# A change to a kernel

A Trainium2 kernel in raw Bass. Each change is traced through the code before it is run; then its result is given, and at the end why.

## The inputs

From the reference program:

~~~python
kernel_name = 'mk_adj_resnorm_d1_adj_r2_b3974e'
_drawn_inputs = setup_inputs
def setup_inputs(seed: int=0):
    np.random.seed(seed)
    _w = jnp.asarray
    def _rec_inputs():
        import jax
        import jax.numpy as jnp
        _gk = jax.random.key(seed)
        x = -0.0002928 + 1 * jax.random.normal(jax.random.fold_in(_gk, 1), (2048, 512), jnp.float32)
        _w = (1.0 + jnp.arange(2048, dtype=jnp.float32)) ** (-0.5)
        _w = _w / _w.mean()
        _pij = jnp.clip(0.00195312 * _w[:, None] * _w[None, :], 0.0, 1.0)
        _a = jax.random.uniform(jax.random.fold_in(_gk, 2), (2048, 2048)) < _pij
        _af = _a.astype(jnp.float32)
        adj = _af
        return (x, adj)
    x, adj = _rec_inputs()
    def _L0_gnn_setup():
        import jax, jax.numpy as jnp
        import numpy as np
        N = 2048
        D_IN = 512
        H = 16
        DH = D_IN // H
        ALPHA = 0.2
        MASK_VAL = -65500.0
        key = jax.random.key(seed)
        ks = jax.random.split(key, 7)
        x = jax.random.normal(ks[0], (N, D_IN), dtype=jnp.float32)
        adj = jax.random.randint(ks[1], (N, N), 0, 2).astype(jnp.float32)
        s = 1.0 / np.sqrt(D_IN)
        W_seq = jax.random.normal(ks[2], (D_IN, D_IN), dtype=jnp.float32) * s
        a1 = jax.random.normal(ks[3], (DH,), dtype=jnp.float32) / np.sqrt(DH)
        a2 = jax.random.normal(ks[4], (DH,), dtype=jnp.float32) / np.sqrt(DH)
        W_out = jax.random.normal(ks[5], (D_IN, D_IN), dtype=jnp.float32) * s
        b_out = jax.random.normal(ks[6], (D_IN,), dtype=jnp.float32) * 0.01
        return {'x': x, 'adj': adj, 'W_seq': W_seq, 'a1': a1, 'a2': a2, 'W_out': W_out, 'b_out': b_out}
    _L0_gnn_all = _L0_gnn_setup()
    _L0_gnn_in = {k: v for k, v in _L0_gnn_all.items() if k in ('W_seq', 'a1', 'a2', 'W_out', 'b_out')}
    del _L0_gnn_all
    return {'x': x, 'adj': adj, 'L0_gnn_W_seq': _L0_gnn_in['W_seq'], 'L0_gnn_a1': _L0_gnn_in['a1'], 'L0_gnn_a2': _L0_gnn_in['a2'], 'L0_gnn_W_out': _L0_gnn_in['W_out'], 'L0_gnn_b_out': _L0_gnn_in['b_out']}
def setup_inputs(seed=0):
    import zlib
    import numpy as np
    out = dict(_drawn_inputs(seed))
    spreads = {}
    factors = {'L0_gnn_b_out': 7.183}
    for name, (base, spread) in spreads.items():
        noise = np.random.default_rng([zlib.crc32(name.encode()), seed]).standard_normal(out[name].shape)
        drawn = base * np.exp(spread * noise) if base else spread * noise
        out[name] = jnp.asarray(drawn.astype(out[name].dtype))
    for name, factor in factors.items():
        out[name] = (out[name] * factor).astype(out[name].dtype)
    return out
~~~

## The kernel

This version passes the check below. Parts that the changes do not touch are left out, as marked.

~~~python
from contextlib import ExitStack
import concourse.bass as bass
from concourse import mybir
F32 = mybir.dt.float32
F16 = mybir.dt.float16
U32 = mybir.dt.uint32
I8 = mybir.dt.int8
F8 = mybir.dt.float8e4
ALU = mybir.AluOpType
ACT = mybir.ActivationFunctionType
AX = mybir.AxisListType
P = 128
N, D, H, DH = 2048, 512, 16, 32
NT = N // P
KT = D // P
SLOPE = 0.2
EPS = 1e-5
HW = DH + 1
VW = 2 * HW
LO = (2.0 ** 11, 1.0)
TOP = 2.0 ** 13
TINY = 2.0 ** -100
EXPONENT = 0x7F800000
EDGE = 56.0
RING = NT
GRP = 4
GROUPS = H // GRP
ITB = 3
BANKS = -(-NT // ITB)
FULL = NT // ITB * ITB
BY_PE, BY_VECTOR = (1, 3), (0, 2)
XS, STAGE, TURNED = 6, 4, 8
FOUR, SIX, EIGHT = (4, 5, 10, 11), (2, 3, 6, 7, 12, 13), (2, 3, 6, 7, 10, 11, 14, 15)
DVE_TILES = ((4, 5, 6, 7, 10, 11, 14, 15),) + (SIX,) * (H - 4) + (EIGHT, SIX, FOUR)
MID, MID_AT = (2,) * H, 7
ROUNDS = (4, 4, 4, 4, 4, 4, 4, 4, 4, 4, 4, 4, 5, 5, 6, 0)
SPLITS = ((), (4,), (5,), (6,), (7,), (8,), (9,), (10,), (11,), (12,), (13,), (14,), (15,), (), (), ())
HALF = H // 2
CAST_AT = {1: (0,), 2: (1,), 4: (2,), 6: (3,), 7: (4,), 9: (5,), 11: (6,), 13: (7,), 14: (8,)}
FIX_AT = {1: (0,), 3: (1,), 5: (2,), 6: (3,), 8: (4,), 10: (5,), 12: (6,), 14: (7,)}
EARLY, MORE = 12, 4
FIRST, THIRD, SECOND, LATE, WHOLE = (slice(a * N // 4, b * N // 4) for a, b in ((0, 2), (2, 3), (2, 4), (3, 4), (0, 4)))
COMPARE_EARLY = {9: (0, 1), 11: (2, 3)}
COMPARE_MORE = {12: (0, 1), 13: (2, 3)}
FIRST_AT, ROUND_AT = {9: (0, 1), 15: (2,)}, {15: (0, 1)}
MAX_AT = {(2, 9): 0, (2, 13): 1, (3, 5): 2, (3, 9): 3}
SUMS_AT = (None,) + (4,) * (H - 1)
VALUES_AT, HIGH_AT, LOW_AT = 1, 6, 9
BEHIND_AT = (None, (6, 8)) + (range(6, NT),) * (H - 3) + ((5, 6, 8, 9),)
FINISH_AT = (11, 12, 13)
THREE_AT = (9, 11, 15)
LAST = 4
def round_range(h):
    first = sum(ROUNDS[:h])
    return range(first, first + ROUNDS[h])
def dve_count(h, jt):
    return sum(len(DVE_TILES[k]) for k in range(h)) + sum(j in DVE_TILES[h] for j in range(jt + 1))
def act_count(h, jt):
    return NT * h + jt + 1 - dve_count(h, jt)
def gat_kernel(nc, x, adj, W_seq, a1, a2, W_out, b_out, out):
    with ExitStack() as ctx:
        def sb(name, shape, dt):
            return ctx.enter_context(nc.sbuf_tensor(name, shape, dt))
        def sem(name):
            return ctx.enter_context(nc.semaphore(name))
        adj8 = sb("adj8", [P, NT // 2, 2 * N], I8)
        Vp = sb("Vp", [P, H, NT, 2, VW], F16)
        acc = sb("acc", [P, NT, H * HW], F32)
        abc = sb("abc", [P, 2, N], F32)
        tring = sb("tring", [P, RING, N], I8)
        low = sb("low", [P, NT, VW], F32)
        cab = sb("cab", [P, GRP, NT, VW], F32)
        ab = sb("ab", [P, NT, 2 * H], F32)
        Es = sb("Es", [P, NT, 2, H], F32)
        xp = sb("xp", [P, NT, 2, HW], F32)
        vsc = sb("vsc", [P, H], F32)
        seq = acc[:].rearrange("p t (h c) -> p t h c", c=HW)
        rows = abc[:].rearrange("p r n -> p (r n)")
        xs = rows[:, 0:XS * D].rearrange("p (r n) -> p r n", r=XS)
        aT = rows[:, 0:4 * P]
        half = D // 2
        WC = half + 2 * H
        flat = Vp[:].rearrange("p h t s c -> p (h t s c)")
        HV = NT * 2 * VW
        stage = flat[:, 4 * HV:4 * HV + 2 * STAGE * N].bitcast(F32).rearrange("p (r n) -> p r n", r=STAGE)
        Wx = flat[:, 4 * HV + 2 * STAGE * N:].bitcast(F32)[:, 0:2 * KT * WC].rearrange("p (k s c) -> p k s c", k=KT, s=2)
        peaks = flat[:, 10 * HV:10 * HV + 2 * P * HALF].bitcast(F32)
        early = flat[:, 14 * HV + 256:15 * HV].bitcast(F32)
        misc = early[:, NT * H:]
        MC = H + HALF
        ones, mx, mx2, mcol = misc[:, 0:P], misc[:, 128:128 + MC], misc[:, 160:160 + HALF], misc[:, 192:193]
        Mb, vinv = misc[:, 196:196 + H], misc[:, 228:228 + H]
        idf = misc[:, 372:372 + P]
        ones16 = ones.bitcast(F16)
        mxc = misc[:, 244:244 + 4 * MC].rearrange("p (c k) -> p c k", c=4)
        mxd = early[:, 0:4 * HALF].rearrange("p (c k) -> p c k", c=4)
        deg = flat[:, 15 * HV + P:15 * HV + P + 8].bitcast(F32)
        noedge = flat[:, 15 * HV + P + 8:15 * HV + P + 16].bitcast(I8)
        E = flat[:, 15 * HV + 2 * P:15 * HV + 2 * P + 4 * NT * H].bitcast(F32).rearrange("p (t s h) -> p t s h", t=NT, s=2)
        spare = cab[:].rearrange("p g t c -> p (g t c)")
        a_row = spare[0:1, 0:2 * P].rearrange("p (r c) -> p r c", r=2)
        a_block, own_rows = (spare[:, 2 * P + 8 * k:2 * P + 8 * (k + 1)].rearrange("p (r h) -> p r h", r=2) for k in range(2))
        row0 = spare[:, 2048:2048 + N]
        WT = spare[:, 1024:1024 + 2 * D].rearrange("p (k n) -> p k n", k=2)
        a12 = adj8[:, 0, 0:8 * DH].bitcast(F32)
        masks = tring[:].rearrange("p (q r) n -> p q (r n)", r=2)
        edge_bytes, mask_bytes = (t.rearrange("p q (n s) -> p q n s", s=2) for t in (adj8[:], masks))
        wtmp = [acc[:, (2 + r) * KT:(3 + r) * KT, 0:D].rearrange("p k (h d) -> p k h d", h=H) for r in range(2)]
        Wo_sb = abc[:, 1, :].rearrange("p (k n) -> p k n", k=KT)
        free = flat.bitcast(F32)
        def pair(k):
            return free[:, 2 * k * D:2 * (k + 1) * D].rearrange("p (r n) -> p r n", r=2)
        xr, hT, zt, et, yt, ot = (pair(k) for k in range(6))
        HID = 4
        hid = free[:, 18 * D:(18 + HID) * D].rearrange("p (r n) -> p r n", r=HID)
        bout = free[:, 14 * D:15 * D]
        rden = free[:, 15 * D:15 * D + NT * H].rearrange("p (t h) -> p t h", t=NT)
        stats = free[:, 16 * D + 32:16 * D + 56].rearrange("p (r c) -> p r c", r=2)
        mv = free[:, 16 * D + 12:16 * D + 16].rearrange("p (r c) -> p r c", r=2)
        rstd = free[:, 16 * D + 16:16 * D + 18]
        shift = free[:, 16 * D + 20:16 * D + 22]
        idl = free[:, 17 * D:17 * D + P]
        mhalf = free[:, 16 * D + 18:16 * D + 19]
        sums = ctx.enter_context(nc.psum_tensor("sums", [P, BANKS, 512], F32))
        bank = [sums[:, k, :] for k in range(BANKS)]
        bank += [ctx.enter_context(nc.psum_tensor(f"bank{k}", [P, 512], F32))[:] for k in range(BANKS, 8)]
        row0_bank = (bank[6], bank[7], bank[6], bank[7])
        Mps = bank[6][:, 2 * P:2 * P + MC]
        scratch = nc.dram_tensor("a_rows", [H, N], F32, kind="Internal")
        scratch2 = nc.dram_tensor("maxima", [1, P * HALF], F32, kind="Internal")
        w_loaded, a12_loaded = [sem(f"w_loaded{k}") for k in range(KT)], sem("a12_loaded")
        a12_spread, a12_copied = sem("a12_spread"), sem("a12_copied")
        a_spread, block_set, block_ready = sem("a_spread"), sem("block_set"), sem("block_ready")
        w_turned, w_copied, wa_made, wa_copied = sem("w_turned"), sem("w_copied"), sem("wa_made"), sem("wa_copied")
        x_loaded = [sem(f"x_loaded{r}") for r in range(XS)]
        adj_loaded = [sem(f"adj_loaded{r}") for r in range(STAGE)]
        ident0, ident, ident_l = sem("ident0"), sem("ident"), sem("ident_l")
        wa_prod, wa_ready = [sem("wa_prod1"), sem("wa_prod2")], sem("wa_ready")
        x_turned, x_copied, seq_made, ab_copied, seq_copied, seq2_made, seq2_copied = (
            sem(s) for s in ("x_turned", "x_copied", "seq_made", "ab_copied", "seq_copied", "seq2_made", "seq2_copied"))
        adj_cast, noedge_set, adj_fixed = (sem(s) for s in ("adj_cast", "noedge_set", "adj_fixed"))
        adj_turned = [sem(f"adj_turned{r}") for r in range(TURNED)]
        above_first, t_first = sem("above_first"), sem("t_first")
        a_turned, a_copied, row0_spread, row0_copied = (sem(s) for s in ("a_turned", "a_copied", "row0_spread", "row0_copied"))
        a_stored = [sem(f"a_stored{t}") for t in range(4)]
        mx2_part, mx2_ready, mx2_stored, peaks_loaded, peak_made = (
            sem(s) for s in ("mx2_part", "mx2_ready", "mx2_stored", "peaks_loaded", "peak_made"))
        ones_set, mx_part, mx_ready, mx_turned, mcol_ready, mx_spread, Mb_ready = (
            sem(s) for s in ("ones_set", "mx_part", "mx_ready", "mx_turned", "mcol_ready", "mx_spread", "Mb_ready"))
        e_in, e_out, r_sum, r_in, r_out = (sem(s) for s in ("e_in", "e_out", "r_sum", "r_in", "r_out"))
        vsc_step, scales_set, e_scaled = sem("vsc_step"), sem("scales_set"), sem("e_scaled")
        xp_made, high_made, v_ready = sem("xp_made"), sem("high_made"), sem("v_ready")
        abc_loaded = [sem("abc_loaded0"), sem("abc_loaded1")]
        above, u_ready, t_ready, t_free = sem("above"), sem("u_ready"), sem("t_ready"), sem("t_free")
        bank0_done, low_copied, joined = sem("bank0_done"), sem("low_copied"), sem("joined")
        adj_done, adj_copied, fin_step = sem("adj_done"), sem("adj_copied"), sem("fin_step")
        wo_loaded, bout_loaded = sem("wo_loaded"), sem("bout_loaded")
        xr_loaded = [sem("xr_loaded0"), sem("xr_loaded1")]
        stored = [sem("stored0"), sem("stored1")]
        den_inv, rden_ready, mhalf_set = sem("den_inv"), sem("rden_ready"), sem("mhalf_set")
        hid_ready, h_turned, h_copied, z_made = (sem(s) for s in ("hid_ready", "h_turned", "h_copied", "z_made"))
        shift_ready, out_last = sem("shift_ready"), sem("out_last")
        z_ready, zneg_ready, e_ready, lifted, y_ready = (sem(s) for s in ("z_ready", "zneg_ready", "e_ready", "lifted", "y_ready"))
        stats_ready, mv_ready, v_eps, rstd_ready, out_ready = (sem(s) for s in ("stats_ready", "mv_ready", "v_eps", "rstd_ready", "out_ready"))
        block = ctx.enter_context(nc.Block())
        x_n = x.rearrange("(q p s) d -> q s p d", p=P, s=2)
        out_n = out.rearrange("(q p s) d -> q s p d", p=P, s=2)
        adj_n = adj.rearrange("(q p s) n -> q s p n", p=P, s=2)
        def x_t(t):
            return x_n[t // 2, t % 2]
        def wa_bank(n):
            return bank[6 + n][:, 0:2 * H].rearrange("p (r h) -> p r h", r=2)
        def column_parts(i, q):
            if i < NT - 1:
                return ((slice(0, D), bank[q]),)
            return (slice(0, D // 2), bank[q][:, 0:D // 2]), (slice(D // 2, D), bank[2][:, 0:D // 2])
        def slot(jt):
            return mask_bytes[:, jt // 2, :, jt % 2]
        def wait_turned(eng, it):
            eng.wait_ge(adj_turned[it % TURNED], 16 * (it // TURNED + 1))
        def mask_columns(h, jt):
            return WHOLE if h > 0 or jt >= MORE else LATE
        def slot_free(eng, h, jt):
            if h > 0:
                eng.wait_ge(t_free, NT * (h - 1) + jt // 2 * 2 + 2)
            else:
                for it in range(jt // 2 * 2, jt // 2 * 2 + 2):
                    wait_turned(eng, it)
        def xT(t):
            if t < HALF:
                return acc[:, 2 * t:2 * t + 2, HALF * HW:HALF * HW + half]
            if t < 10:
                kept = low[:].rearrange("p t c -> p (t c)")[:, (t - 8) * D:(t - 7) * D]
            elif t < 12:
                kept = WT[:, t - 10, :]
            else:
                kept = rows[:, N + (t - 12) * D:N + (t - 11) * D]
            return kept.rearrange("p (r c) -> p r c", r=2)
        def xT_part(t, k):
            return xT(t)[:, k // 2, k % 2 * P:(k % 2 + 1) * P]
        def first_bank(t):
            return bank[2 + t % 4][:, 0:WC]
        def second_bank(t):
            return bank[3 + (t % 3 if t < 6 else (t - 3) % 5)][:, 0:half]
        def row(h):
            return abc[:, (h + 1) % 2, :] if h > 0 else row0
        def row_loaded(eng, h):
            if h == 0:
                eng.wait_ge(row0_copied, 4)
            else:
                eng.wait_ge(abc_loaded[h % 2], 16 * ((h + 1) // 2))
        def load_a(eng, r, a):
            eng.dma_start(a_row[:, r, :].rearrange("p (q d) -> p q d", d=DH),
                          a.rearrange("(o q d) -> o q d", o=1, q=1).to_broadcast([1, P // DH, DH])).then_inc(a12_loaded, 16)
        def load_w(eng, k):
            eng.dma_start(Wx[:, k, :, 0:half], W_seq[k * P:(k + 1) * P, :].rearrange("p (s c) -> p s c", s=2)).then_inc(w_loaded[k], 16)
        @block.sync
        def _(sp):
            def load_x(t):
                if t >= XS:
                    sp.wait_ge(x_turned, t - XS + 1)
                sp.dma_start(xs[:, t % XS, :], x_t(t)).then_inc(x_loaded[t % XS], 16)
            def load_adj(t):
                if t >= STAGE:
                    sp.wait_ge(adj_cast, t - STAGE + 1)
                sp.dma_start(stage[:, t % STAGE, :], adj_n[t // 2, t % 2]).then_inc(adj_loaded[t % STAGE], 16)
            load_a(sp, 0, a1)
            load_x(0)
            for k in range(0, KT, 2):
                load_w(sp, k)
            for t in range(1, XS - 2):
                load_x(t)
            def turn_adj(it):
                sp.wait_ge(adj_fixed, it + 1)
                if it >= TURNED:
                    wait_turned(sp, it - TURNED)
                sp.dma_start(adj8[:].bitcast(F16)[:, :, it * P:(it + 1) * P],
                             tring[:, it, :].bitcast(F16), transpose=True).then_inc(adj_turned[it % TURNED], 16)
            load_adj(0)
            load_x(4)
            load_adj(1)
            load_x(5)
            load_adj(2)
            load_x(6)
            load_adj(3)
            load_x(7)
            for t in range(NT):
                if t + STAGE < NT:
                    load_adj(t + STAGE)
                for n in range(8 + 2 * t, min(10 + 2 * t, NT)):
                    load_x(n)
                turn_adj(t)
            sp.wait_ge(a_copied, 1)
            for t in range(4):
                sp.dma_start(scratch.rearrange("h (g t n) -> t h g n", g=4, t=4)[t],
                             aT[2 * H * t:2 * H * t + H, :].rearrange("p (g n) -> p g n", g=4)).then_inc(a_stored[t], 16)
            for t in range(4):
                sp.wait_ge(a_stored[t], 16)
            for h in range(1, H):
                if h == 2:
                    sp.wait_ge(seq2_made, NT)
                if h >= 2:
                    sp.wait_ge(t_ready, NT * (h - 1))
                if h == 5:
                    sp.wait_ge(mx2_ready, 1)
                    sp.dma_start(scratch2.rearrange("o (h p) -> (o p) h", p=P), mx2, allow_slow_non_contiguous=True).then_inc(mx2_stored, 16)
                    sp.wait_ge(mx2_stored, 16)
                    sp.dma_start(peaks, scratch2[0:1, :].partition_broadcast(P)).then_inc(peaks_loaded, 16)
                sp.dma_start(row(h), scratch[h:h + 1, :].partition_broadcast(P)).then_inc(abc_loaded[h % 2], 16)
            sp.wait_ge(t_ready, NT * (H - 1))
            sp.dma_start(Wo_sb, W_out.rearrange("(k p) n -> p k n", p=P)).then_inc(wo_loaded, 16)
            sp.wait_ge(t_free, NT * (H - 2))
            sp.dma_start(bout, b_out.rearrange("(o d) -> o d", o=1).partition_broadcast(P)).then_inc(bout_loaded, 16)
            for i in range(NT + 2):
                r = i % 2
                if i < NT:
                    if i >= 2:
                        sp.wait_ge(y_ready, i - 1)
                    sp.dma_start(xr[:, r, :], x_t(i)).then_inc(xr_loaded[r], 16)
                if i >= 2:
                    if i <= NT:
                        sp.wait_ge(out_ready, i - 1)
                    else:
                        sp.wait_ge(out_last, 1)
                    sp.dma_start(out_n[(i - 2) // 2, i % 2], ot[:, r, :]).then_inc(stored[r], 16)
            for q in range(2):
                sp.wait_ge(stored[q], 16 * NT // 2)
        @block.tensor
        def _(pe):
            def warm(n, into=bank[2]):
                for _ in range(n):
                    pe.matmul(into[:, 0:2 * P], ones16[:, 0:P], ones16, start=True, stop=True)
            def turn_x(t):
                r = t % 2
                pe.wait_ge(x_loaded[t % XS], 16 * (t // XS + 1))
                if t >= 2:
                    pe.wait_ge(x_copied, t - 1)
                for k in range(KT):
                    mm = pe.transpose(bank[r][:, k * P:(k + 1) * P], xs[:, t % XS, k * P:(k + 1) * P], idf)
                mm.then_inc(x_turned, 1)
            def project(t, parts=(BY_VECTOR[0],) + BY_PE + (BY_VECTOR[1],)):
                pe.wait_ge(x_copied, t + 1)
                if t >= 4:
                    pe.wait_ge(ab_copied, t - 3)
                    pe.wait_ge(seq_copied, t - 3)
                for k in parts:
                    if t == 0 and k in BY_PE:
                        pe.wait_ge(wa_copied, BY_PE.index(k) + 1)
                    elif t == 0:
                        pe.wait_ge(wa_ready, 2 * (BY_VECTOR.index(k) + 1))
                    mm = pe.matmul(first_bank(t), xT_part(t, k), Wx[:, k, 0, :], start=(k == BY_VECTOR[0]), stop=(k == BY_VECTOR[1]))
                return mm
# ... lines 313 to 326 left out
            def turn_w(n):
                k = BY_PE[n]
                pe.wait_ge(w_loaded[k], 16)
                for j in range(KT):
                    mm = pe.transpose(bank[6 + n][:, j * P:(j + 1) * P], Wx[:, k, j // 2, j % 2 * P:(j % 2 + 1) * P], idf)
                mm.then_inc(w_turned, 1)
            def w_times_a(n):
                pe.wait_ge(w_copied, n + 1)
                for j in range(KT):
                    mm = pe.matmul(wa_bank(n)[:, :, j * H // KT:(j + 1) * H // KT], WT[:, n, j * P:(j + 1) * P], a_block, start=True, stop=True)
                mm.then_inc(wa_made, 1)
            def spread_row0(c, tiles):
                pe.wait_ge(ab_copied, tiles[-1] + 1)
                if c >= 2:
                    pe.wait_ge(row0_copied, c - 1)
                for t in tiles:
                    mm = pe.transpose(row0_bank[c][:, t % 4 * P:(t % 4 + 1) * P], ab[:, t, 0:1].to_broadcast([P, P]), idf)
                    if t % 4 == 3:
                        mm.then_inc(row0_spread, 1)
            pe.wait_ge(ones_set, 1)
            warm(14)
            pe.wait_ge(a12_loaded, 32)
            pe.matmul(bank[5][:, 0:2 * DH], ones[0:1, :], a_row[:, :, 0:DH], start=True, stop=True).then_inc(a12_spread, 1)
            for r in range(2):
                mm = pe.matmul(bank[4][:, 4 * r:4 * (r + 1)], a_row[:, r, :], ones[0:1, 0:4], start=True, stop=True)
            mm.then_inc(a_spread, 1)
            warm(5)
# ... lines 354 to 372 left out
            def mask_products(h, jt, tiles):
                for it in tiles:
                    b, c = it // ITB, it % ITB
                    mm = pe.matmul(bank[b][:, c * 2 * VW:(c + 1) * 2 * VW],
                                   slot(jt)[:, it * P:(it + 1) * P].bitcast(F8), Vp[:, h, jt, :, :],
                                   start=(jt == 0 and c == 0), stop=(jt == NT - 1), skip_group_check=True)
                return mm
            def adj_products(s):
                it, g = s % NT, s // NT
                pe.wait_ge(v_ready, GRP * (g + 1))
                if s < 2:
                    pe.wait_ge(seq2_copied, 12 + s)
                if s >= 2:
                    pe.wait_ge(adj_copied, s - 1)
                for jt in range(NT):
                    for part in range(2):
                        mm = pe.matmul(bank[6 + s % 2][:, 0:GRP * HW], edge_bytes[:, jt // 2, it * P:(it + 1) * P, jt % 2].bitcast(F8),
                                       Vp[:, GRP * g:GRP * (g + 1), jt, part, HW:VW],
                                       start=(jt == 0 and part == 0), stop=(jt == NT - 1 and part == 1))
                mm.then_inc(adj_done, 1)
            def first_products(q):
                pe.wait_ge(v_ready, 1)
                pe.wait_ge(t_first, q + 1)
                for jt in (2 * q, 2 * q + 1):
                    mask_products(0, jt, range(NT // 2))
            for t in range(NT):
# ... lines 399 to 401 left out
                if t == 1:
                    pe.wait_ge(mx_ready, 1)
                    pe.transpose(bank[6][0:MC, 0:P], mx, idf).then_inc(mx_turned, 1)
                if t == 2:
                    pe.wait_ge(mcol_ready, 1)
                    pe.matmul(Mps, mcol[0:MC, :].to_broadcast([MC, P]), idf[0:MC, 0:MC], start=True, stop=True).then_inc(mx_spread, 1)
                    pe.wait_ge(row0_copied, 4)
                    for g in range(4):
                        mm = pe.transpose(bank[7][:, g * P:(g + 1) * P], ab[:, 4 * g:4 * (g + 1), :].rearrange("p t c -> p (t c)"), idf)
                    mm.then_inc(a_turned, 1)
                for q in FIRST_AT.get(t, ()):
                    first_products(q)
                for s in ROUND_AT.get(t, ()):
                    adj_products(s)
            for q in range(3, EARLY // 2):
                first_products(q)
            pe.wait_ge(seq2_copied, NT)
            for h in range(H):
                pe.wait_ge(v_ready, h + 1)
                if h > 0:
                    pe.wait_ge(joined, h)
                for jt in range(NT if h < H - 1 else NT - LAST):
                    pe.wait_ge(t_ready, NT * h + jt + 1)
                    mask_products(h, jt, range(NT // 2 if h == 0 and jt < EARLY else 0, NT)).then_inc(t_free, 1)
                    if h > 0 and jt == MID_AT:
                        for s in round_range(h)[:MID[h]]:
                            adj_products(s)
                if h == H - 1:
                    for b in range(BANKS):
                        for jt in range(NT - LAST, NT):
                            if b == 0:
                                pe.wait_ge(t_ready, NT * h + jt + 1)
                            mm = mask_products(h, jt, range(b * ITB, min((b + 1) * ITB, NT)))
                        if b == 0:
                            mm.then_inc(bank0_done, 1)
                    mm.then_inc(t_free, LAST)
                for s in round_range(h)[MID[h]:]:
                    adj_products(s)
            pe.wait_ge(wo_loaded, 16)
            pe.wait_ge(ident_l, 2)
            pe.wait_ge(adj_copied, NT * GROUPS)
            for i in range(NT + 1):
                if i < NT:
                    pe.wait_ge(hid_ready, i + 1)
                    if i >= 2:
                        pe.wait_ge(h_copied, i - 1)
                    for k in range(KT):
                        mm = pe.transpose(bank[6 + i % 2][:, k * P:(k + 1) * P], hid[:, i % HID, k * P:(k + 1) * P], idl)
                    mm.then_inc(h_turned, 1)
                if i >= 1:
                    q = (i - 1) % 2
                    pe.wait_ge(h_copied, i)
                    if i <= 2:
                        pe.wait_ge(joined, H + i - 1)
                    else:
                        pe.wait_ge(z_ready, i - 2)
                    for c, into in column_parts(i - 1, q):
                        for k in range(KT):
# ... lines 460 to 463 left out
        def _(act):
# ... lines 465 to 467 left out
            def copy_x(t):
                act.wait_ge(x_turned, t + 1)
                act.copy(xT(t), bank[t % 2].rearrange("p (r c) -> p r c", r=2)).then_inc(x_copied, 1)
            def copy_w(n):
                act.wait_ge(w_turned, n + 1)
                act.copy(WT[:, n, :], bank[6 + n]).then_inc(w_copied, 1)
            def cast_adj(it):
                r = it % 4
                act.wait_ge(adj_loaded[it % STAGE], 16 * (it // STAGE + 1))
                if it >= 4:
                    act.wait_ge(noedge_set, it - 3)
                act.activation(tring[:, it, :], stage[:, it % STAGE, :], ACT.Copy, scale=EDGE,
                               accum_out=deg[:, r:r + 1]).then_inc(adj_cast, 1)
            def copy_second(t):
                act.wait_ge(seq2_made, t + 1)
                act.copy(seq[:, t, HALF:H, 0:DH], second_bank(t).rearrange("p (h d) -> p h d", d=DH)).then_inc(seq2_copied, 1)
            def copy_row0(c):
                act.wait_ge(row0_spread, c + 1)
                act.copy(row(0)[:, c * 512:(c + 1) * 512], row0_bank[c]).then_inc(row0_copied, 1)
            def copy_wa(n):
                act.wait_ge(wa_made, n + 1)
                act.copy(Wx[:, BY_PE[n], 0, half:WC].rearrange("p (r h) -> p r h", r=2), wa_bank(n)).then_inc(wa_copied, 1)
# ... lines 490 to 495 left out
            def sign(h, jt, columns):
                return act.activation(slot(jt)[:, columns], row(h)[:, columns], ACT.Sign, bias=ab[:, jt, H + h:H + h + 1], scale=-1.0)
# ... lines 498 to 504 left out
            def mask(h, jt):
                slot_free(act, h, jt)
                sign(h, jt, mask_columns(h, jt)).then_inc(u_ready, 1)
            def split_high(k):
                act.wait_ge(xp_made, k + 1)
                for s in range(2):
                    high = act.activation(Vp[:, k, :, 0, s * HW:(s + 1) * HW], xp[:, :, s, :], ACT.Copy, scale=1.0 / LO[s])
                high.then_inc(high_made, 1)
            def copy_adj_sums(s):
                it, g = s % NT, s // NT
                act.wait_ge(adj_done, s + 1)
                act.activation(acc[:, it, GRP * HW * g:GRP * HW * (g + 1)], bank[6 + s % 2][:, 0:GRP * HW],
                               ACT.Copy).then_inc(adj_copied, 1)
            def by_bank(tiles):
                return sums[:, tiles.start // ITB:tiles.stop // ITB, 0:ITB * 2 * VW].rearrange("p b (c w) -> p b c w", c=ITB)
            def copy_low(tiles):
                for s in range(2):
                    if tiles.stop <= FULL:
                        into = low[:, tiles, s * HW:(s + 1) * HW].rearrange("p (b c) w -> p b c w", c=ITB)
                        made = by_bank(tiles)[:, :, :, VW + s * HW:VW + (s + 1) * HW]
                    else:
                        into, made = low[:, FULL, s * HW:(s + 1) * HW], bank[BANKS - 1][:, VW + s * HW:VW + (s + 1) * HW]
                    copied = act.activation(into, made, ACT.Copy, scale=1.0 / LO[s])
                return copied
# ... lines 529 to 571 left out
            for h in range(1, H):
                row_loaded(act, h)
                among, behind = list(round_range(h - 1)[:MID[h - 1]]), list(round_range(h - 1)[MID[h - 1]:])
                for jt in range(NT):
# ... lines 576 to 582 left out
                    if jt == SUMS_AT[h] + (h == 1):
                        act.wait_ge(joined, h - 1)
                        act.wait_ge(t_free, NT * h)
                        copy_low(slice(0, FULL))
                        copy_low(slice(FULL, NT)).then_inc(low_copied, 1)
                    if jt in BEHIND_AT[h] and behind:
                        copy_adj_sums(behind.pop(0))
# ... lines 590 to 593 left out
            act.wait_ge(bank0_done, 1)
            copy_low(slice(0, ITB)).then_inc(low_copied, 1)
            act.wait_ge(t_free, NT * H)
            copy_low(slice(ITB, FULL))
            copy_low(slice(FULL, NT)).then_inc(low_copied, 1)
            def turn_hidden(i):
                act.wait_ge(h_turned, i + 1)
                if i >= 2:
                    act.wait_ge(z_made, i - 1)
                act.copy(hT[:, i % 2, :], bank[6 + i % 2]).then_inc(h_copied, 1)
# ... lines 604 to 623 left out
        def _(dve):
# ... lines 625 to 632 left out
            for n, k in enumerate(BY_VECTOR):
                dve.wait_ge(w_loaded[k], 16)
                dve.tensor_tensor(wtmp[0][:, k].rearrange("p (s h) d -> p s h d", s=2),
                                  Wx[:, k, :, 0:half].rearrange("p s (h d) -> p s h d", d=DH),
                                  a12[:, 0:DH].unsqueeze(1).unsqueeze(1).to_broadcast([P, 2, H // 2, DH]), ALU.mult).then_inc(wa_prod[0], 1)
                for r in range(2):
                    dve.wait_ge(wa_prod[r], n + 1)
                    dve.tensor_reduce(Wx[:, k, 0, half + r * H:half + (r + 1) * H], wtmp[r][:, k], AX.X, ALU.add).then_inc(wa_ready, 1)
            def fix_adj(it):
                r, rows = it % 4, tring[:, it, :].bitcast(U32)
                dve.wait_ge(adj_cast, it + 1)
                dve.tensor_scalar(noedge[:, 4 * r:4 * r + 4], deg[:, r:r + 1].to_broadcast([P, 4]), 0.0, EDGE,
                                  ALU.is_equal, ALU.mult).then_inc(noedge_set, 1)
                dve.wait_ge(noedge_set, it + 1)
                dve.tensor_tensor(rows, rows, noedge[:, 4 * r:4 * r + 4].bitcast(U32).to_broadcast([P, N // 4]),
                                  ALU.bitwise_or).then_inc(adj_fixed, 1)
            def copy_first(t):
                dve.wait_ge(seq_made, t + 1)
                dve.tensor_copy(ab[:, t, :], first_bank(t)[:, half:WC]).then_inc(ab_copied, 1)
                dve.tensor_copy(seq[:, t, 0:HALF, 0:DH], first_bank(t)[:, 0:half].rearrange("p (h d) -> p h d", d=DH)).then_inc(seq_copied, 1)
            def largest(c, into, heads):
                return dve.tensor_reduce(into, seq[:, 4 * c:4 * (c + 1), heads, 0:DH].rearrange("p t h d -> p h t d"), AX.XY, ALU.max,
                                         apply_absolute_value=True)
            def powers(heads, peak, n):
                dve.tensor_scalar(vsc[:, heads], peak, TINY, None, ALU.max).then_inc(vsc_step, 1)
                dve.wait_ge(vsc_step, 3 * n + 1)
                dve.tensor_scalar(vinv[:, heads].bitcast(U32), vsc[:, heads].bitcast(U32), EXPONENT, EXPONENT, ALU.bitwise_and, ALU.bitwise_xor).then_inc(vsc_step, 1)
                dve.tensor_scalar(vsc[:, heads].bitcast(U32), vsc[:, heads].bitcast(U32), EXPONENT, None, ALU.bitwise_and).then_inc(vsc_step, 1)
            def scale_factors(n, heads):
                dve.wait_ge(vsc_step, 3 * (n + 1))
                dve.wait_ge(e_out, 2)
                for s in range(2):
                    dve.scalar_tensor_tensor(out=Es[:, :, s, heads], in0=E[:, :, s, heads], scalar=LO[s] * TOP / 2,
                                             in1=vinv[:, heads].unsqueeze(1).to_broadcast([P, NT, HALF]),
                                             op0=ALU.mult, op1=ALU.mult).then_inc(e_scaled, 1)
            def above_row(h, jt, columns):
                return dve.tensor_scalar(slot(jt)[:, columns], row(h)[:, columns], ab[:, jt, H + h:H + h + 1], -1.0, ALU.is_gt, ALU.mult)
            def join_adj(q, columns):
                words, edges = (t[:, q, 2 * columns.start:2 * columns.stop].bitcast(U32) for t in (masks, adj8))
                return dve.tensor_tensor(words, edges, words, ALU.bitwise_and)
            def made(h, q):
                if 2 * q + 1 in DVE_TILES[h]:
                    dve.wait_ge(above, dve_count(h, 2 * q + 1))
                else:
                    dve.wait_ge(u_ready, act_count(h, 2 * q + 1))
            def join_first(q):
                if 2 * q < MORE:
                    dve.wait_ge(above_first, 2 * q + 2)
                else:
                    made(0, q)
                join_adj(q, FIRST).then_inc(t_first, 1)
            def join_rest(q):
                if 2 * q < MORE:
                    dve.wait_ge(above_first, 2 * MORE)
                made(0, q)
                join_adj(q, SECOND if 2 * q < EARLY else WHOLE).then_inc(t_ready, 2)
            for t in range(NT):
# ... lines 690 to 699 left out
                if t % 4 == 3:
                    c = t // 4
                    dve.wait_ge(ab_copied, t + 1)
                    dve.tensor_reduce(mxc[:, c, 0:H], ab[:, 4 * c:t + 1, H:2 * H].rearrange("p t h -> p h t"), AX.X, ALU.min,
                                      negate=True).then_inc(mx_part, 1)
                    dve.wait_ge(seq_copied, t + 1)
                    largest(c, mxc[:, c, H:MC], slice(0, HALF)).then_inc(mx_part, 1)
            dve.wait_ge(mx_part, 8)
            dve.tensor_reduce(mx, mxc.rearrange("p c k -> p k c"), AX.X, ALU.max).then_inc(mx_ready, 1)
            def values(k):
                dve.tensor_tensor(xp[:], seq[:, :, k, :].unsqueeze(2).to_broadcast([P, NT, 2, HW]),
                                  Es[:, :, :, k:k + 1].to_broadcast([P, NT, 2, HW]), ALU.mult).then_inc(xp_made, 1)
            def split_low(k):
                dve.wait_ge(high_made, k + 1)
                for s in range(2):
                    low = dve.scalar_tensor_tensor(out=Vp[:, k, :, 1, s * HW:(s + 1) * HW],
                                                   in0=Vp[:, k, :, 0, s * HW:(s + 1) * HW], scalar=-LO[s],
                                                   in1=xp[:, :, s, :], op0=ALU.mult, op1=ALU.add)
                low.then_inc(v_ready, 1)
            def join(h, tiles):
                into, lo = cab[:, h % GRP, tiles, :], low[:, tiles, :]
                if tiles.stop <= FULL:
                    high = sums[:, tiles.start // ITB:tiles.stop // ITB, 0:ITB * 2 * VW].rearrange("p b (c w) -> p b c w", c=ITB)[:, :, :, 0:VW]
                    into, lo = (t.rearrange("p (b c) w -> p b c w", c=ITB) for t in (into, lo))
                else:
                    high, into, lo = bank[BANKS - 1][:, 0:VW], cab[:, h % GRP, FULL, :], low[:, FULL, :]
                return dve.tensor_tensor(into, lo, high, ALU.add)
            def finish(step, first, n, done, tiles=slice(0, NT)):
                nt, k = tiles.stop - tiles.start, first % GRP
                part = [cab[:, k:k + n, tiles, s * HW:(s + 1) * HW].rearrange("p h t c -> p t h c") for s in range(2)]
                acc_h, R = seq[:, tiles, first:first + n, :], ab[:, tiles, first:first + n]
                if step == 0:
                    dve.wait_ge(adj_copied, NT * (first // GRP + 1))
                    dve.tensor_tensor(acc_h, acc_h, part[1], ALU.subtract).then_inc(fin_step, 1)
                if step == 1:
                    dve.wait_ge(r_out, 1)
                    dve.wait_ge(fin_step, 3 * done + 1)
                    dve.tensor_tensor(acc_h, acc_h, R.unsqueeze(3).to_broadcast([P, nt, n, HW]), ALU.mult).then_inc(fin_step, 1)
                if step == 2:
                    dve.wait_ge(fin_step, 3 * done + 2)
                    dve.tensor_tensor(acc_h, acc_h, part[0], ALU.add).then_inc(fin_step, 1)
            def inverse(n, tiles, heads):
                dve.reciprocal(rden[:, tiles, heads], seq[:, tiles, heads, DH]).then_inc(den_inv, 1)
                dve.wait_ge(den_inv, n + 1)
                dve.tensor_tensor(rden[:, tiles, heads], rden[:, tiles, heads],
                                  vsc[:, heads].unsqueeze(1).to_broadcast([P, tiles.stop - tiles.start, heads.stop - heads.start]),
                                  ALU.mult).then_inc(rden_ready, 1)
            def compare(h, jt):
                slot_free(dve, h, jt)
                above_row(h, jt, mask_columns(h, jt)).then_inc(above, 1)
            fix_adj(8)
            dve.wait_ge(mx_turned, 1)
            dve.tensor_reduce(mcol[0:MC, :], bank[6][0:MC, 0:P], AX.X, ALU.max).then_inc(mcol_ready, 1)
            fix_adj(9)
            dve.wait_ge(mx_spread, 1)
            dve.tensor_tensor(E[:, :, 0, :], ab[:, :, H:2 * H], Mps[:, 0:H].unsqueeze(1).to_broadcast([P, NT, H]), ALU.add).then_inc(e_in, 1)
            powers(slice(0, HALF), Mps[:, H:MC], 0)
            dve.tensor_copy(Mb, Mps[:, 0:H]).then_inc(Mb_ready, 1)
            Mrow = Mb.unsqueeze(1).to_broadcast([P, NT, H])
            fix_adj(10)
            scale_factors(0, slice(0, HALF))
            dve.wait_ge(e_scaled, 2)
            dve.wait_ge(scales_set, 1)
# ... lines 763 to 770 left out
            dve.wait_ge(r_sum, 1)
            dve.tensor_scalar(ab[:, :, 0:H], ab[:, :, 0:H], 0.0, None, ALU.max).then_inc(r_in, 1)
            row_loaded(dve, 0)
            split_low(0)
# ... lines 775 to 794 left out
            compare(0, 11)
            join_first(3)
            join_first(4)
            join_first(5)
            compare(0, 14)
            compare(0, 15)
            for it in range(NT // 2, NT):
                wait_turned(dve, it)
            for q in range(NT // 2):
                join_rest(q)
            for h in range(1, H):
                row_loaded(dve, h)
                for jt in range(NT):
                    if jt + 1 in DVE_TILES[h]:
                        compare(h, jt + 1)
                    if jt % 2 == 1:
                        made(h, jt // 2)
                        join_adj(jt // 2, WHOLE).then_inc(t_ready, 2)
                    if (h, jt) in MAX_AT:
                        dve.wait_ge(seq2_copied, NT)
                        largest(MAX_AT[h, jt], mxd[:, MAX_AT[h, jt], :], slice(HALF, H)).then_inc(mx2_part, 1)
                    if h == 3 and jt == 14:
                        dve.wait_ge(mx2_part, 4)
                        dve.tensor_reduce(mx2, mxd.rearrange("p c k -> p k c"), AX.X, ALU.max).then_inc(mx2_ready, 1)
                    if h == 4 and jt == 7:
                        dve.wait_ge(peaks_loaded, 16)
                        dve.tensor_reduce(mx2, peaks.rearrange("p (h q) -> p h q", q=P), AX.X, ALU.max).then_inc(peak_made, 1)
                        dve.wait_ge(peak_made, 1)
                        powers(slice(HALF, H), mx2, 1)
                    if h == 4 and jt == 10:
                        scale_factors(1, slice(HALF, H))
                    if h == 5 and jt == 0:
                        dve.wait_ge(e_scaled, 4)
                        dve.wait_ge(scales_set, 2)
                    if h == H - 1 and jt == SUMS_AT[h]:
                        for step in range(3):
                            finish(step, h - GRP, 1, h - GRP)
                        dve.wait_ge(fin_step, 3 * (h - GRP + 1))
                        inverse(0, slice(0, NT), slice(0, H - GRP))
                    if jt == SUMS_AT[h]:
                        dve.wait_ge(low_copied, h)
                        if h > GRP:
                            dve.wait_ge(fin_step, 3 * (h - GRP))
                        join(h - 1, slice(0, FULL))
                        join(h - 1, slice(FULL, NT)).then_inc(joined, 1)
                    for k in SPLITS[h]:
                        if jt == LOW_AT:
                            split_low(k)
                        if jt == VALUES_AT:
                            dve.wait_ge(v_ready, k)
                            values(k)
                    if GRP <= h < H - 1 and jt in FINISH_AT:
                        finish(FINISH_AT.index(jt), h - GRP, 1, h - GRP)
                    if h == H - 1 and jt in THREE_AT:
                        dve.wait_ge(joined, h)
                        finish(THREE_AT.index(jt), H - GRP, GRP - 1, H - GRP)
            def hidden(i):
                if i >= HID:
                    dve.wait_ge(h_turned, i - HID + 1)
                dve.tensor_tensor(hid[:, i % HID, :].rearrange("p (h d) -> p h d", h=H), seq[:, i, :, 0:DH],
                                  rden[:, i, :].unsqueeze(2).to_broadcast([P, H, DH]), ALU.mult).then_inc(hid_ready, 1)
            for part, tiles in enumerate((slice(0, ITB), slice(ITB, NT))):
                done = H - GRP + 1 + part
                dve.wait_ge(low_copied, H + part)
                if part == 0:
                    join(H - 1, tiles).then_inc(joined, 1)
                else:
                    join(H - 1, slice(ITB, FULL))
                    join(H - 1, slice(FULL, NT)).then_inc(joined, 1)
                dve.wait_ge(joined, H + part)
                for step in range(3):
                    finish(step, H - 1, 1, done, tiles)
                dve.wait_ge(fin_step, 3 * (done + 1))
                inverse(1 + part, tiles, slice(H - GRP, H))
                dve.wait_ge(rden_ready, 2 + part)
                if part == 0:
# ... lines 871 to 873 left out
            def bias(i, c, made, n):
                dve.wait_ge(z_made, n)
                dve.tensor_tensor(zt[:, i % 2, c], made, bout[:, c], ALU.add).then_inc(z_ready, 1)
            def lift(i, c, n):
                r = i % 2
                dve.wait_ge(z_ready, n)
                if i >= 2:
                    dve.wait_ge(out_ready, i - 1)
                dve.wait_ge(xr_loaded[r], 16 * (i // 2 + 1))
                dve.scalar_tensor_tensor(out=yt[:, r, c], in0=zt[:, r, c], scalar=0.0, in1=xr[:, r, c],
                                         op0=ALU.max, op1=ALU.add).then_inc(lifted, 1)
            def elu(i, c, n):
                r = i % 2
                dve.wait_ge(e_ready, n)
                dve.wait_ge(lifted, n)
                dve.scalar_tensor_tensor(out=yt[:, r, c], in0=et[:, r, c], scalar=-1.0, in1=yt[:, r, c],
                                         op0=ALU.add, op1=ALU.add).then_inc(y_ready, 1)
            def statistics(i):
                r = i % 2
                dve.wait_ge(y_ready, i + 1)
                dve.bn_stats(stats[:, r, 0:6], yt[:, r, :]).then_inc(stats_ready, 1)
                dve.wait_ge(stats_ready, i + 1)
                if i >= 2:
                    dve.wait_ge(shift_ready, i - 1)
                dve.bn_aggr(mv[:, r, :], stats[:, r, 0:6]).then_inc(mv_ready, 1)
            for i in range(NT - 1):
                bias(i, slice(0, D), bank[i % 2], i + 1)
                if i > 0:
                    statistics(i - 1)
                if i + ITB < NT:
                    hidden(i + ITB)
                lift(i, slice(0, D), i + 1)
                elu(i, slice(0, D), i + 1)
            i, r = NT - 1, (NT - 1) % 2
            (left, made0), (right, made1) = column_parts(i, r)
# ... lines 909 to 924 left out
        def _(pool):
            pool.memset(idf, 0.0).then_inc(ident0, 1)
            pool.wait_ge(ident0, 1)
            pool.affine_select(out=idf, in_=idf, compare_op=ALU.not_equal, fill=1.0, base=0,
# ... lines 929 to 938 left out
            for k in BY_VECTOR:
                pool.wait_ge(w_loaded[k], 16)
                pool.tensor_tensor(wtmp[1][:, k].rearrange("p (s h) d -> p s h d", s=2),
                                   Wx[:, k, :, 0:half].rearrange("p s (h d) -> p s h d", d=DH),
                                   a12[:, DH:2 * DH].unsqueeze(1).unsqueeze(1).to_broadcast([P, 2, H // 2, DH]), ALU.mult).then_inc(wa_prod[1], 1)
            pool.wait_ge(seq_copied, NT)
            for n, heads in enumerate((slice(0, HALF), slice(HALF, H))):
                pool.wait_ge(vsc_step, 3 * (n + 1))
                if n == 1:
                    pool.wait_ge(seq2_copied, NT)
                pool.tensor_copy(seq[:, :, heads, DH], vsc[:, heads].unsqueeze(1).to_broadcast([P, NT, HALF])).then_inc(scales_set, 1)
            pool.wait_ge(t_free, NT * (H - 2))
            pool.memset(idl, 0.0).then_inc(ident_l, 1)
# ... lines 952 to 955 left out
            def inverse_deviation(i):
                r = i % 2
                pool.wait_ge(mv_ready, i + 1)
                if i >= 2:
                    pool.wait_ge(out_ready, i - 1)
                pool.tensor_scalar(rstd[:, r:r + 1], mv[:, r, 1:2], EPS, None, ALU.add).then_inc(v_eps, 1)
                pool.wait_ge(v_eps, i + 1)
                pool.tensor_tensor(rstd[:, r:r + 1], rstd[:, r:r + 1], mhalf, ALU.pow).then_inc(rstd_ready, 1)
                if i < NT - 1:
                    pool.wait_ge(rstd_ready, i + 1)
                    pool.tensor_scalar(shift[:, r:r + 1], mv[:, r, 0:1], rstd[:, r:r + 1], -1.0, ALU.mult, ALU.mult).then_inc(shift_ready, 1)
# ... lines 967 to 969 left out
_INS = ["x", "adj", "L0_gnn_W_seq", "L0_gnn_a1", "L0_gnn_a2", "L0_gnn_W_out", "L0_gnn_b_out"]
def kernel(**inputs):
# ... lines 972 to 977 left out
    for name in _INS:
        a = _np.ascontiguousarray(inputs[name])
        arrays[f"in_{name}_dram"] = a
        args.append(nc.dram_tensor(f"in_{name}_dram", a.shape, _mybir.dt.from_np(a.dtype), kind="ExternalInput").ap())
    args.append(nc.dram_tensor("out_0_dram", (N, D), F32, kind="ExternalOutput").ap())
# ... lines 983 to 986 left out
~~~

## The check

Each version is built for the chip and then run in the instruction-level simulator with its race detector on. The run must end, and the outputs must be finite and agree with the reference within bounds. A version can fail by a data race, a semaphore race, a deadlock, NaN or inf, wrong values, a read of memory that it has not written, or a refusal by the build. The simulator fills memory that was never written with NaN and refuses most reads of bytes that still belong to an earlier tile.

## Change 1, to the kernel above

~~~diff
--- before.py
+++ after.py
@@ -84,7 +84,6 @@
         HV = NT * 2 * VW
         stage = flat[:, 4 * HV:4 * HV + 2 * STAGE * N].bitcast(F32).rearrange("p (r n) -> p r n", r=STAGE)
         Wx = flat[:, 4 * HV + 2 * STAGE * N:].bitcast(F32)[:, 0:2 * KT * WC].rearrange("p (k s c) -> p k s c", k=KT, s=2)
-        peaks = flat[:, 10 * HV:10 * HV + 2 * P * HALF].bitcast(F32)
         early = flat[:, 14 * HV + 256:15 * HV].bitcast(F32)
         misc = early[:, NT * H:]
         MC = H + HALF
@@ -127,7 +126,7 @@
         row0_bank = (bank[6], bank[7], bank[6], bank[7])
         Mps = bank[6][:, 2 * P:2 * P + MC]
         scratch = nc.dram_tensor("a_rows", [H, N], F32, kind="Internal")
-        scratch2 = nc.dram_tensor("maxima", [1, P * HALF], F32, kind="Internal")
+        turned2, Mps2 = bank[6][0:HALF, P:2 * P], bank[6][:, 2 * P:2 * P + HALF]
         w_loaded, a12_loaded = [sem(f"w_loaded{k}") for k in range(KT)], sem("a12_loaded")
         a12_spread, a12_copied = sem("a12_spread"), sem("a12_copied")
         a_spread, block_set, block_ready = sem("a_spread"), sem("block_set"), sem("block_ready")
@@ -143,8 +142,8 @@
         above_first, t_first = sem("above_first"), sem("t_first")
         a_turned, a_copied, row0_spread, row0_copied = (sem(s) for s in ("a_turned", "a_copied", "row0_spread", "row0_copied"))
         a_stored = [sem(f"a_stored{t}") for t in range(4)]
-        mx2_part, mx2_ready, mx2_stored, peaks_loaded, peak_made = (
-            sem(s) for s in ("mx2_part", "mx2_ready", "mx2_stored", "peaks_loaded", "peak_made"))
+        mx2_part, mx2_ready, mx2_turned, mcol2_ready, mx2_spread = (
+            sem(s) for s in ("mx2_part", "mx2_ready", "mx2_turned", "mcol2_ready", "mx2_spread"))
         ones_set, mx_part, mx_ready, mx_turned, mcol_ready, mx_spread, Mb_ready = (
             sem(s) for s in ("ones_set", "mx_part", "mx_ready", "mx_turned", "mcol_ready", "mx_spread", "Mb_ready"))
         e_in, e_out, r_sum, r_in, r_out = (sem(s) for s in ("e_in", "e_out", "r_sum", "r_in", "r_out"))
@@ -261,11 +260,6 @@
                     sp.wait_ge(seq2_made, NT)
                 if h >= 2:
                     sp.wait_ge(t_ready, NT * (h - 1))
-                if h == 5:
-                    sp.wait_ge(mx2_ready, 1)
-                    sp.dma_start(scratch2.rearrange("o (h p) -> (o p) h", p=P), mx2, allow_slow_non_contiguous=True).then_inc(mx2_stored, 16)
-                    sp.wait_ge(mx2_stored, 16)
-                    sp.dma_start(peaks, scratch2[0:1, :].partition_broadcast(P)).then_inc(peaks_loaded, 16)
                 sp.dma_start(row(h), scratch[h:h + 1, :].partition_broadcast(P)).then_inc(abc_loaded[h % 2], 16)
             sp.wait_ge(t_ready, NT * (H - 1))
             sp.dma_start(Wo_sb, W_out.rearrange("(k p) n -> p k n", p=P)).then_inc(wo_loaded, 16)
@@ -423,6 +417,9 @@
                 for jt in range(NT if h < H - 1 else NT - LAST):
                     pe.wait_ge(t_ready, NT * h + jt + 1)
                     mask_products(h, jt, range(NT // 2 if h == 0 and jt < EARLY else 0, NT)).then_inc(t_free, 1)
+                    if h == GRP and jt == 1:
+                        pe.wait_ge(mcol2_ready, 1)
+                        pe.matmul(Mps2, mcol[0:HALF, :].to_broadcast([HALF, P]), idf[0:HALF, 0:HALF], start=True, stop=True).then_inc(mx2_spread, 1)
                     if h > 0 and jt == MID_AT:
                         for s in round_range(h)[:MID[h]]:
                             adj_products(s)
@@ -435,6 +432,10 @@
                         if b == 0:
                             mm.then_inc(bank0_done, 1)
                     mm.then_inc(t_free, LAST)
+                if h == GRP - 1:
+                    pe.wait_ge(mx2_ready, 1)
+                    pe.wait_ge(adj_copied, round_range(h)[MID[h]] - 1)
+                    pe.transpose(turned2, mx2, idf).then_inc(mx2_turned, 1)
                 for s in round_range(h)[MID[h]:]:
                     adj_products(s)
             pe.wait_ge(wo_loaded, 16)
@@ -816,12 +817,13 @@
                     if h == 3 and jt == 14:
                         dve.wait_ge(mx2_part, 4)
                         dve.tensor_reduce(mx2, mxd.rearrange("p c k -> p k c"), AX.X, ALU.max).then_inc(mx2_ready, 1)
-                    if h == 4 and jt == 7:
-                        dve.wait_ge(peaks_loaded, 16)
-                        dve.tensor_reduce(mx2, peaks.rearrange("p (h q) -> p h q", q=P), AX.X, ALU.max).then_inc(peak_made, 1)
-                        dve.wait_ge(peak_made, 1)
-                        powers(slice(HALF, H), mx2, 1)
-                    if h == 4 and jt == 10:
+                    if h == GRP and jt == 5:
+                        dve.wait_ge(mx2_turned, 1)
+                        dve.tensor_reduce(mcol[0:HALF, :], turned2, AX.X, ALU.max).then_inc(mcol2_ready, 1)
+                    if h == GRP and jt == 7:
+                        dve.wait_ge(mx2_spread, 1)
+                        powers(slice(HALF, H), Mps2, 1)
+                    if h == GRP and jt == 10:
                         scale_factors(1, slice(HALF, H))
                     if h == 5 and jt == 0:
                         dve.wait_ge(e_scaled, 4)
~~~

### Trace

1. The diff, in order.
- `peaks` (SBUF view of `flat` from `10 * HV`) goes.
- `scratch2` (DRAM) goes. `turned2 = bank[6][0:HALF, P:2*P]` (partitions 0–7, columns 128–255) and `Mps2 = bank[6][:, 2*P:2*P+HALF]` (columns 256–263) appear.
- `mx2_stored`, `peaks_loaded`, `peak_made` go. `mx2_turned`, `mcol2_ready`, `mx2_spread` come.
- sync: at `h == 5` the wait on `mx2_ready`, both DMAs and the wait on `mx2_stored` go.
- tensor: in head 4 after jt 1, wait `mcol2_ready` and a matmul into `Mps2`.
- tensor: at the end of head 3's products, waits on `mx2_ready` and `adj_copied`, then a transpose into `turned2`.
- vector: in head 4, jt 5 reduces `turned2` into `mcol[0:8]`; jt 7 runs `powers` from `Mps2`; jt 10 is the same with `GRP` written for 4.

2. Removed waits. `mx2_ready` is now waited on by the tensor engine only. `mx2_stored` guarded only the removed load, and `peaks_loaded` and `peak_made` only the removed reductions. The row DMA for h = 5 keeps its `t_ready` wait. Nothing else among the printed lines uses these names.

3. Operand legality. `pe.transpose(turned2, mx2, idf)` turns `[128, 8]` into `[8, 128]` fp32, which is the shape of `turned2`. `Mps2` gets `mcol[0:8]` broadcast as `[8,128]` against `idf[0:8,0:8]`, giving `[128,8]`. Both write PSUM from the tensor engine. The vector engine reads one PSUM tensor in each new use. All legal.

4. Are the SBUF sources alive? `mx2`, `mcol` and `idf` lie in `misc`, inside head 14's part of `Vp`: `early` holds (2112 − 256)/2 = 928 words, `misc` begins at 256, and `idf` ends at 256 + 500 = 756. `SPLITS[11] = (14,)`, so values for head 14 are made while h = 11. The last new use is in h = 4. That closes.

5. Can the new waits deadlock? After head 3, `mx2_ready` comes from the vector engine at h = 3, jt 14. The tensor engine has already needed `t_ready` 64, which the vector engine gives at h = 3, jt 15, later in its queue. Satisfied. `round_range(3)` is 12..15, `MID[3]` is 2, so the other wait is `adj_copied >= 14 - 1 = 13`. `adj_products(14)`, the next call, has `pe.wait_ge(adj_copied, s - 1)`, also 13. It is no stronger than the wait already there.

6. The loop between vector and tensor. The vector engine in h = 4, jt 5 waits `mx2_turned`, whose transpose stands before head 4's `pe.wait_ge(joined, 4)`. Join for head 3 happened at jt 4. Then `mcol2_ready` is set; tensor head 4 needs `t_ready` 66, given at jt 1. The matmul runs and sets `mx2_spread`, wanted at jt 7. Between them are `adj_products(14)` and `(15)`, needing `adj_copied` 13 and 14, from Scalar's `among` copies of 12 and 13, whose place is in left-out lines. They carried the same demand before. No cycle shows.

7. Is bank 6 free when the transpose writes? `adj_products(12)` uses `bank[6 + 12 % 2]` = bank 6, and its copy is the 13th. The wait for 13 closes that. `adj_products(13)` is in bank 7.

8. Does `turned2` survive until it is read? The lines after the transpose are:
`for s in round_range(h)[MID[h]:]: adj_products(s)`
so s = 14 goes first, into `bank[6 + s % 2][:, 0:GRP * HW]` = bank 6, columns 0 to 4·33 − 1 = 131, all 128 partitions. `turned2` occupies columns 128–255 on partitions 0–7. Columns 128–131 overlap.

9. What might hold `adj_products(14)` back until the vector engine has read? Its waits are `v_ready >= 4` and `adj_copied >= 13`; the second is met already, and v_ready 4 was needed by head 3 itself. Neither depends on `mcol2_ready`. The only tensor wait on `mcol2_ready` is in head 4 after jt 1, behind both adj rounds. So 32 matmuls into bank 6 directly follow the transpose.

10. Could the vector read be ordered the other way, after round 14? The read needs `mx2_turned`, incremented by the transpose itself, before round 14. In its own queue it stands after jt 4's join (`low_copied` 4, from `t_free` 64, incremented before the transpose) and after `made(4, 2)`. Tile 5 is not in `SIX`, so that waits `u_ready` for Scalar's mask (4, 5). Scalar's copy of sum 14 is in `behind`, taken only where `jt in BEHIND_AT[4]` = 6 onwards, and so gives no order at jt 5. The read of columns 128–131 and the write of the same words have no order in either direction.

11. Does it matter beyond the overlap? The PSUM page of the Trainium skill says two engines on one bank and quadrant at once collide even at disjoint columns. The tensor engine writes bank 6, quadrant 0 through the whole of round 14 while the vector engine may reduce `turned2` from it. In values, four of the 128 per-partition maxima for each of eight heads could be replaced by sums; a power-of-two scale might absorb that or not.

12. Other accesses of bank 6. The `Mps2` matmul in head 4 waits only for `mcol2_ready`, while Scalar's copy of sum 14 reads bank 6 at jt 6 or later: nothing orders the two. The `powers` read of `Mps2` comes after jt 7's `t_ready` increment, which lets the tensor engine reach `MID_AT = 7` and `adj_products(16)` in bank 6. That round waits for `adj_copied` 15 and for nothing from `powers`. Two more unordered pairs in one bank.

13. Weighing. Build rules and the wait graph hold. Step 10's pair is met first: a real overlap of four columns with no semaphore between write and read, on every schedule. Wrong values are possible but come after it, and the detector is expected to report the unordered access in bank 6. The forecast is a data race.

Verdict before the run: it fails with a data race (chance of passing: 4 in 100).

### Result

The version failed with a data race.

~~~text
PsumBankConflict: PSUM bank conflict (core 0): DVE READ(bank6) and the earlier PE WRITE(bank6) both use PSUM bank 6, partitions 0-31, and nothing orders them: the earlier instruction is PE instruction #1765 and engine DVE is only synchronized with PE instructions through #1733.
Prior Instruction I-2247 :  PE Matmult out=[dt.float32@bank6_set:[[512, 128], [1, 132]]] in=[dt.float16@Vp_set+2079:[[33792, 128], [2112, 4], [1, 33]], dt.float8e4@adj8_set+32257:[[32768, 128], [2, 128]]] start_tensor_calc=False stop_tensor_calc=True tile_size=(128, 128) tile_position=(0, 0)  update:S[adj_done]++1
Current Instruction I-8750 : DVE TensorReduce wait:S[mx2_turned]>=1 out=[dt.float32@Vp_set+15360:[[16896, 8], [1, 1]]] in=[dt.float32@bank6_set+128:[[512, 8], [1, 128]]] op=AluOpType.max axis=AxisListType.X  update:S[mcol2_ready]++1
~~~

## Trying a fix

Steps 8 to 10 found it: PE #1765 is the last matmul of `adj_products(14)` (columns 0 to 131, `adj_done`), I-8750 the `turned2` reduction, ordered only through #1733, the transpose. Step 12's Scalar copy needs curing too; its `powers` pair is already ordered by `v_ready` 8.

~~~diff
--- before.py
+++ after.py
@@ -418,5 +418,8 @@
                     pe.wait_ge(t_ready, NT * h + jt + 1)
                     mask_products(h, jt, range(NT // 2 if h == 0 and jt < EARLY else 0, NT)).then_inc(t_free, 1)
-                    if h == GRP and jt == 1:
+                    if h == GRP and jt == 5:
+                        pe.wait_ge(mx2_ready, 1)
+                        pe.wait_ge(adj_copied, round_range(GRP - 1)[MID[GRP - 1]] + 1)
+                        pe.transpose(turned2, mx2, idf).then_inc(mx2_turned, 1)
                         pe.wait_ge(mcol2_ready, 1)
                         pe.matmul(Mps2, mcol[0:HALF, :].to_broadcast([HALF, P]), idf[0:HALF, 0:HALF], start=True, stop=True).then_inc(mx2_spread, 1)
@@ -433,8 +436,4 @@
                             mm.then_inc(bank0_done, 1)
                     mm.then_inc(t_free, LAST)
-                if h == GRP - 1:
-                    pe.wait_ge(mx2_ready, 1)
-                    pe.wait_ge(adj_copied, round_range(h)[MID[h]] - 1)
-                    pe.transpose(turned2, mx2, idf).then_inc(mx2_turned, 1)
                 for s in round_range(h)[MID[h]:]:
                     adj_products(s)
~~~

Waiting for `adj_copied` 15 puts round 14 and Scalar's copy before the transpose; `mcol2_ready` orders the reduction before `Mps2`. Round 16 needs `v_ready` 8, from `split_low(7)` at vector jt 9, after `powers` at jt 7. The new wait chain could deadlock: tensor jt 5 needs `t_ready` 70, given before the reduction's wait, and Scalar's copy at jt 6 seems independent of later vector work. Left-out Scalar lines remain the main risk. Chance of passing: 88 in 100.

The patched version passed the check.

The run confirms that both faults in bank 6 are gone; the patched version was not run on a chip. The patch cures them and keeps the whole change. It adds one wait of the tensor engine, in head 4 after jt 5, for Scalar's copy of sum 14; the wait for the reduction of `turned2`, which stood after jt 1, moves there too. The forecast's "seems independent" rested partly on left-out Scalar lines; the pass shows no deadlock. No single hunk was tested alone.

## Why change 1 failed

The rule comes from the message and the PSUM page of the Trainium skill: two engines on one bank and quadrant need an order, whatever the columns. Before the change the maxima went through `scratch2` and `peaks`, so in head 3 and head 4 bank 6 held only `adj_products` rounds, whose `adj_copied` wait covered their one reader. A chip would be exposed too: overlapping accesses raise `PSUM_COLLISION`, the reader mostly gets wrong data, and round 14 may also overwrite four columns before the reduce.

The trace in hindsight. Steps 8 to 10 decided it and hold. One claim in step 12 is false: `adj_products(16)` does wait for something behind `powers`. Its group is g = 1, so it waits for `v_ready` 8, which `split_low(7)` gives in head 4 at jt 9 (`SPLITS[4]` is `(7,)`, `LOW_AT` is 9). That stands behind jt 7's `powers` in the vector queue, and `powers` itself waits for its read of `Mps2` through `vsc_step`, so this pair is ordered. Step 12's other pair, the `Mps2` matmul against the copy of sum 14, was a real gap that the run did not get as far as reporting. In the patched version the wait for `adj_copied` 15 closes it. Step 2 is wrong about `peak_made`: it guarded the read of `mx2` by the old `powers` call, not a reduction, and the wait on `mx2_spread` takes its place. Step 6 rested partly on left-out Scalar lines.

To carry over. When a small result is put into a PSUM bank that another stream of matmuls reuses, check that the next write to the same quadrants of that bank is ordered after the small result's reader, not only that the result waits for the bank to be free; within one quadrant disjoint columns do not help.
